# A change to a kernel

A Trainium2 kernel in Tile for eight cores. Each change is traced through the code before it is run; then its result is given, and at the end why.

## The inputs

From the reference program:

~~~python
kernel_name = 'mk_adj_resnorm_d2_adj_r2_6adcec'
_drawn_inputs = setup_float32
def setup_float32(seed: int=0):
    np.random.seed(seed)
    _w = jnp.asarray
    def _rec_inputs():
        import jax
        import jax.numpy as jnp
        _gk = jax.random.key(0)
        x = -0.0002928 + 1 * jax.random.normal(jax.random.fold_in(_gk, 1), (8192, 128), jnp.float32)
        _a = jax.random.bernoulli(jax.random.fold_in(_gk, 2), 0.000488281, (8192, 8192))
        _a = jnp.logical_or(_a, jnp.eye(8192, dtype=bool))
        _af = _a.astype(jnp.float32)
        _af = _af * jax.random.uniform(jax.random.fold_in(_gk, 3), (8192, 8192), jnp.float32, 0.05, 6.10351e-05)
        adj = _af
        return (x, adj)
    x, adj = _rec_inputs()
    def _L0_gnn_setup():
        import jax, jax.numpy as jnp
        import numpy as np
        N_NODES = 8192
        D_FEAT = 128
        key = jax.random.key(0)
        k1, k2, k3, k4 = jax.random.split(key, 4)
        X = jax.random.normal(k1, (N_NODES, D_FEAT), dtype=jnp.float32)
        A_hat = jax.random.uniform(k2, (N_NODES, N_NODES), dtype=jnp.float32) / N_NODES
        w = jax.random.uniform(k3, (N_NODES,), dtype=jnp.float32)
        W_agg = jax.random.normal(k4, (D_FEAT, D_FEAT), dtype=jnp.float32) / np.sqrt(D_FEAT)
        return {'X': X, 'A_hat': A_hat, 'w': w, 'W_agg': W_agg}
    _L0_gnn_all = _L0_gnn_setup()
    _L0_gnn_in = {k: v for k, v in _L0_gnn_all.items() if k in ('w', 'W_agg')}
    del _L0_gnn_all
    def _L1_gnn_setup():
        import jax, jax.numpy as jnp
        import numpy as np
        N = 8192
        F_IN = 128
        F_OUT = 128
        EPS = 0.0001
        key = jax.random.key(0)
        k1, k2, k3 = jax.random.split(key, 3)
        features = jax.random.normal(k1, (N, F_IN), dtype=jnp.float32)
        adj = jax.random.uniform(k2, (N, N), dtype=jnp.float32)
        limit = float(np.sqrt(6.0 / (F_IN + F_OUT)))
        weight = jax.random.uniform(k3, (F_IN, F_OUT), dtype=jnp.float32, minval=-limit, maxval=limit)
        return {'features': features, 'adj': adj, 'weight': weight}
    _L1_gnn_all = _L1_gnn_setup()
    _L1_gnn_in = {k: v for k, v in _L1_gnn_all.items() if k in ('weight',)}
    del _L1_gnn_all
    return {'x': x, 'adj': adj, 'L0_gnn_w': _L0_gnn_in['w'], 'L0_gnn_W_agg': _L0_gnn_in['W_agg'], 'L1_gnn_weight': _L1_gnn_in['weight']}
def setup_float32(seed=0):
    import zlib
    import numpy as np
    out = dict(_drawn_inputs(seed))
    spreads = {}
    factors = {}
    for name, (base, spread) in spreads.items():
        noise = np.random.default_rng([zlib.crc32(name.encode()), seed]).standard_normal(out[name].shape)
        drawn = base * np.exp(spread * noise) if base else spread * noise
        out[name] = jnp.asarray(drawn.astype(out[name].dtype))
    for name, factor in factors.items():
        out[name] = (out[name] * factor).astype(out[name].dtype)
    return out
def setup_inputs():
    return {k: jnp.asarray(v).astype(jnp.bfloat16) for k, v in setup_float32(0).items()}
~~~

## The kernel

This version passes the check below.

~~~python
from contextlib import ExitStack
import concourse.bass as bass
from concourse import mybir
from concourse.libnrt import PhysicalAddress, logical_to_physical_core_id
F32 = mybir.dt.float32
BF16 = mybir.dt.bfloat16
ACTF = mybir.ActivationFunctionType
ALU = mybir.AluOpType
ENG = mybir.EngineType
NB = 4
NK = 8
NR = 8
P = 128
NSTAGE = 7
def input_shard_spec():
    return {
        "adj": (("core_a", "core_b", "hbm"), None),
        "L0_gnn_w": (("core_a", "core_b", "hbm"),),
    }
class Plan:
    def __init__(self, ahead):
        self.tasks = {}
        self.ahead = ahead
    def add(self, name, eng, dur, deps=(), prio=0, lat=0.0, emit=None):
        self.tasks[name] = dict(eng=eng, dur=dur, deps=list(deps), prio=prio, lat=lat, emit=emit, n=len(self.tasks))
    def order(self):
        done, start, free = {}, {}, {}
        left = dict(self.tasks)
        while left:
            best = {}
            for name, t in left.items():
                if any(d not in done for d in t["deps"]):
                    continue
                ready = max([done[d] for d in t["deps"]], default=0.0)
                if t["eng"] == "dma" and t["prio"] and next(n for n in left if left[n]["eng"] == "dma" and left[n]["prio"]) != name:
                    continue
                best.setdefault(t["eng"], []).append((ready, name))
            pick = None
            for eng, c in best.items():
                f = free.get(eng, 0.0)
                s = max(f, min(r for r, _ in c))
                seen = s
                if eng in self.ahead:
                    urgent = [(left[n]["prio"], max(f, r)) for r, n in c if left[n]["prio"] <= 0 and r <= s + self.ahead[eng]]
                    if urgent:
                        seen = s = min(urgent)[1]
                    else:
                        seen = s + self.ahead[eng]
                name = min((n for r, n in c if r <= s), key=lambda n: (left[n]["prio"], left[n]["n"]))
                if pick is None or (seen, left[name]["n"]) < pick[:2]:
                    pick = (seen, left[name]["n"], name, s)
            name, s = pick[2:]
            t = left.pop(name)
            start[name] = s
            free[t["eng"]] = s + t["dur"]
            done[name] = s + t["dur"] + t["lat"]
        return sorted(start, key=lambda n: (start[n], self.tasks[n]["n"])), start
def kernel(tc, ins, outs):
    nc = tc.nc
    x, adj, wv, W0, W1 = (ins[k] for k in ("x", "adj", "L0_gnn_w", "L0_gnn_W_agg", "L1_gnn_weight"))
    out = outs[0]
    pid = nc.scalar.partition_id()
    x_k = x[:, :].rearrange("(r p e) d -> p r (e d)", r=NR, p=P, e=NK)
    w_k = wv[:].rearrange("(p e) -> p e", p=P, e=NK)
    a_k = adj[:, :].rearrange("(qq ii e) (r q c) -> e qq q ii r c", qq=4, ii=32, e=NK, r=NR, q=4, c=256)
    o_k = out[:, :].rearrange("(r p e) d -> p r e d", r=NR, p=P, e=NK)
    with ExitStack() as es:
        const = es.enter_context(tc.tile_pool(name="const", bufs=1))
        stage = es.enter_context(tc.tile_pool(name="stage", bufs=NSTAGE))
        work = es.enter_context(tc.tile_pool(name="work", bufs=2))
        ps0 = es.enter_context(tc.tile_pool(name="ps0", bufs=2, space=bass.MemoryType.PSUM))
        ps1 = es.enter_context(tc.tile_pool(name="ps1", bufs=1, space=bass.MemoryType.PSUM))
        psw = es.enter_context(tc.tile_pool(name="psw", bufs=2, space=bass.MemoryType.PSUM))
        Xs = const.tile([P, NR, NK, P], BF16, name="Xs")
        Xf = Xs[:].rearrange("p r e d -> p (r e d)")
        X1 = const.tile([P, NK, NR, P], BF16, name="X1")
        At = [const.tile([P, 32, 2, 4, 32], F32, name=f"At{b}") for b in range(NB)]
        w0 = const.tile([P, P], BF16, name="w0")
        w1 = const.tile([P, P], BF16, name="w1")
        w1l = const.tile([P, P], BF16, name="w1l")
        w1e = const.tile([P, P + 1], BF16, name="w1e")
        xo = const.tile([P, NK, P], BF16, name="xo")
        wl = const.tile([P, NK], BF16, name="wl")
        sg = const.tile([P, NK], F32, name="sg")
        sc = const.tile([P, NK], F32, name="sc")
        sel = const.tile([P, 1], F32, name="sel")
        eps = const.tile([P, 1], F32, name="eps")
        dmy = const.tile([P, 1], F32, name="dmy")
        wrm = const.tile([P, 4 * P], BF16, name="wrm")
        x1o = const.tile([P, NK, P], BF16, name="x1o")
        snd = [const.tile([P, P], BF16, name=f"snd{k}") for k in range(NK)]
        osd = [const.tile([P, 2, P], BF16, name=f"osd{b}") for b in range(NB)]
        acc1 = [ps1.tile([P, 2, P], F32, name=f"acc1_{k}") for k in range(NB)]
        nc.vector.memset(eps[:], 1e-5)
        nc.vector.memset(wrm[:], 0.0)
        for k in range(NK):
            nc.gpsimd.memset(snd[k][:, P - 1:P], 1.0)
        nc.gpsimd.iota(sel[:], pattern=[[0, 1]], base=-(P - 1), channel_multiplier=1, allow_small_or_imprecise_dtypes=True)
        nc.gpsimd.dma_start(out=wl[:], in_=w_k)
        nc.gpsimd.dma_start(out=w0[:], in_=W0[:, :])
        cc = es.enter_context(tc.collective(
            replica_groups=[list(range(8))], shared_outs=[X1[:], Xs[:]], sems=2 * NK + 3))
        es.enter_context(tc.manual_schedule(engines={ENG.PE, ENG.DVE, ENG.Activation}))
        def consts():
            nc.scalar.activation(sg[:], wl[:], ACTF.Sigmoid)
            nc.scalar.activation(dmy[:], eps[:], ACTF.Sqrt)
            nc.vector.tensor_scalar(sc[:], sg[:], -1.0, 2.0, op0=ALU.mult, op1=ALU.add)
        def late_consts():
            nc.gpsimd.dma_start(out=w1[:], in_=W1[:, :])
            nc.gpsimd.dma_start(out=w1l[:], in_=W1[P - 1:P, :].broadcast_to([P, P]))
            nc.gpsimd.tensor_sub(w1e[:, :P], w1[:], w1l[:])
            nc.gpsimd.tensor_scalar(w1e[:, P:], sel[:], 0.0, None, op0=ALU.is_equal)
        def moving(b):
            return At[b][:].rearrange("p t c a i -> p t (c a i)").bitcast(BF16).rearrange("p t (i two) -> p t i two", two=2)
        T = {}
        def half(me, j):
            r = 4 * (me % 2) + 2 * j
            return slice(r, r + 2)
        def load_x():
            for arm in tc.SwitchCoreId([ENG.SP]):
                for j in range(2):
                    rr = half(arm.logical % NR, j)
                    nc.sync.dma_start(out=Xs[:, rr].rearrange("p r e d -> p r (e d)"), in_=x_k[:, rr])
        def send_x():
            for arm in tc.SwitchCoreId([ENG.Pool]):
                me = arm.logical % NR
                phys = logical_to_physical_core_id(arm.logical - me + (me ^ 1), arm.node_id_4)
                pa = PhysicalAddress.from_phys(phys, node_id=arm.node_id_4)
                assert arm.pa.phys // 2 == phys // 2
                for j in range(2):
                    part = Xs[:, half(me, j)].rearrange("p r e d -> p (r e d)")
                    cc.remote_dma_fused([bass.RemoteDMATransfer(
                        srcs=[bass.Src(part)],
                        dsts=[bass.Dst(part, rid=pa.rid, pnc=pa.pnc, write_sem=cc.sems[2 * NK + 1 + j].sem)],
                        dma_engine_mask=0xffff)])
            for j in range(2):
                cc.wait_inc(cc.sems[2 * NK + 1 + j], 16, acquire=[Xs[:, 2 * j:2 * j + 2], Xs[:, 4 + 2 * j:6 + 2 * j]])
        def own_x(e0, e1):
            nc.scalar.copy(xo[:, e0:e1].rearrange("p e d -> p (e d)"),
                           Xs[:, bass.ds(pid, 1), e0:e1].rearrange("p r e d -> p (r e d)"))
        def load_a(k, qq):
            st = T["st", k, qq] = stage.tile([P, NR, 256], BF16, name="st")
            for q in range(4):
                nc.sync.dma_start(out=st[32 * q:32 * q + 32], in_=a_k[k, qq, q])
        def transpose(k, qq, h):
            nc.vector.transpose(
                At[k // 2][:, 16 * h:16 * h + 16, k % 2, qq].rearrange("p (r b) i -> p r b i", b=NB),
                T["st", k, qq][:, 4 * h:4 * h + 4].rearrange("p r c -> p (r c)").bitcast(F32).rearrange(
                    "p (r jj b) -> p r b jj", r=4, b=NB))
        def l0(k, h, rs):
            if ("acc", k) not in T:
                T["acc", k] = ps0.tile([P, 8, 64], F32, name="acc0")
            acc = T["acc", k]
            Ab = moving(k // 2)
            c0 = (k % 2) * P + 64 * h
            for r in rs:
                for e in range(NK):
                    nc.tensor.matmul(acc[:, h], Xs[:, r, e], Ab[:, r * 4 + e // 2, c0:c0 + 64, e % 2],
                                     start=(r == 0 and e == 0 and h == 0),
                                     stop=(r == NR - 1 and e == NK - 1), skip_group_check=True)
        def copy0(k):
            y = T["y", k] = work.tile([P, P], BF16, name="y0")
            nc.scalar.copy(y[:], T["acc", k][:, 0:2].rearrange("p h i -> p (h i)"))
        def mmz0(k):
            z = T["z", k] = psw.tile([P, 4 * P], F32, name="z")
            nc.tensor.matmul(z[:, :P], T["y", k][:], w0[:], start=True, stop=True)
        def relu0(k):
            t = T["t", k] = work.tile([P, P], F32, name="t0")
            nc.scalar.activation(t[:], T["z", k][:, :P], ACTF.Relu, scale=sg[:, k:k + 1])
        def stats(h, key, p0=0, p1=P):
            tag = str(key[0])
            st = work.tile([P, 6], F32, name=f"bs{tag}")
            mv = work.tile([P, 2], F32, name=f"mv{tag}")
            nc.vector.bn_stats(st[p0:p1], h[p0:p1])
            nc.vector.bn_aggr(mv[p0:p1], st[p0:p1])
            T[key] = [h, mv]
        def root(key, p0=0, p1=P):
            sd = work.tile([P, 1], F32, name=f"sd{key[0]}")
            nc.scalar.activation(sd[p0:p1], T[key][1][p0:p1, 1:2], ACTF.Sqrt, bias=eps[p0:p1])
            T[key].append(sd)
        def normal(dst, w, key, p0=0, p1=P):
            h, mv, sd = T[key]
            rs = work.tile([P, 1], F32, name=f"rs{key[0]}")
            nc.vector.reciprocal(rs[p0:p1], sd[p0:p1])
            nc.vector.tensor_scalar(dst, h[p0:p1, :w], mv[p0:p1, 0:1], rs[p0:p1], op0=ALU.subtract, op1=ALU.mult)
            T[key].append(rs)
        def ln0(k):
            h_ = work.tile([P, P], F32, name="h0")
            nc.vector.scalar_tensor_tensor(h_[:], xo[:, k], sc[:, k:k + 1], T["t", k][:], op0=ALU.mult, op1=ALU.add)
            stats(h_, (0, k))
        def exch(k):
            h_, mv, sd, rs = T[0, k]
            inc = cc.remote_dma_broadcast_einops(X1[:, k], snd[k][:], remote_sem=cc.sems[k], repeat="R p d -> S p R d")
            nc.gpsimd.tensor_scalar(x1o[:, k], h_[:], mv[:, 0:1], rs[:], op0=ALU.subtract, op1=ALU.mult)
            cc.wait_inc(cc.sems[k], inc, acquire=[X1[:, k]])
        A = lambda n, h: (n, acc1[n][:, h])
        pieces = [(i, 0, P, A(i % 4, i // 4)) for i in range(NK - 1)]
        pieces += [(NK - 1, 0, 64, A(3, 1)), (NK - 1, 64, P, A(1, 0))]
        NI = len(pieces)
        started = set()
        def l1(k, n, a):
            i, p0, p1, (bank, acc) = pieces[n]
            Ab = moving(i // 2)
            c0 = (i % 2) * P
            bank = (bank, n == NI - 1)
            for r in range(NR):
                nc.tensor.matmul(acc[:, a:a + 64], X1[:, k, r], Ab[:, r * 4 + k // 2, c0 + a:c0 + a + 64, k % 2],
                                 start=bank not in started, stop=k == NK - 1 and r == NR - 1, skip_group_check=True)
                started.add(bank)
        def copy1(n):
            i, p0, p1, (_, acc) = pieces[n]
            if ("y1", i) not in T:
                T["y1", i] = work.tile([P, P], BF16, name="y1")
                if p1 < P:
                    nc.scalar.copy(T["y1", i][:, p1:], wrm[:, p1:P])
            nc.scalar.copy(T["y1", i][:, p0:p1], acc[:, p0:p1])
        def mmz1(n):
            i = pieces[n][0]
            z = T["z1", n] = psw.tile([P, 4 * P], F32, name="z")
            nc.tensor.matmul(z[:, :P + 1], T["y1", i][:], w1e[:], start=True, stop=True)
        def recip1(n):
            _, p0, p1, _ = pieces[n]
            rr = T["rr", n] = work.tile([P, 1], F32, name="rr")
            nc.vector.reciprocal(rr[p0:p1], T["z1", n][p0:p1, P:P + 1])
        def relu1(n):
            _, p0, p1, _ = pieces[n]
            t = T["t1", n] = work.tile([P, P], F32, name="t1")
            nc.scalar.activation(t[p0:p1], T["z1", n][p0:p1, :P], ACTF.Relu, scale=T["rr", n][p0:p1])
        def ln1(n):
            i, p0, p1, _ = pieces[n]
            h_ = work.tile([P, P], F32, name="h1")
            nc.vector.scalar_tensor_tensor(h_[p0:p1], T["t1", n][p0:p1], 1e-4, x1o[p0:p1, i], op0=ALU.add, op1=ALU.add)
            stats(h_, (1, n), p0, p1)
        def store(n):
            i, p0, p1, _ = pieces[n]
            b, c = i // 2, i % 2
            if b < NB - 1:
                if c == 0:
                    return
                Ost = Xf[:, 2048 * b:2048 * b + 2048].rearrange("p (r c d) -> p r c d", r=NR, c=2)
                inc = cc.remote_dma_broadcast_einops(Ost, osd[b][:], remote_sem=cc.sems[NK + n], repeat="R p c d -> S p R c d")
                cc.wait_inc(cc.sems[NK + n], inc, acquire=[Ost])
                nc.sync.dma_start(out=o_k[:, :, 2 * b:2 * b + 2].rearrange("p r e d -> p r (e d)"),
                                  in_=Ost.rearrange("p r c d -> p r (c d)"))
                return
            Ost = Xf[:, 2048 * b:2048 * b + 2048].rearrange("p (r c d) -> p r c d", r=NR, c=2)
            mine = Ost[p0:p1, :, c]
            inc = cc.remote_dma_broadcast_einops(mine, osd[b][p0:p1, c], remote_sem=cc.sems[NK + n], repeat="R p d -> S p R d")
            cc.wait_inc(cc.sems[NK + n], inc, acquire=[mine])
            if c == 1:
                for a in range(p0, p1, 32):
                    nc.sync.dma_start(out=o_k[a:a + 32, :, 2 * b:2 * b + 2].rearrange("p r e d -> p r (e d)"),
                                      in_=Ost[a:a + 32].rearrange("p r c d -> p r (c d)"))
        def warm(n):
            for _ in range(n):
                nc.tensor.matmul(acc1[3][:].rearrange("p a i -> p (a i)"), wrm[:, :P], wrm[:, :2 * P], start=True, stop=True)
        load_x()
        send_x()
        warm(64)
        pl = Plan({"dve": 0.45, "pe": 0.05})
        halves = [(k, qq) for k in range(NK) for qq in range(4)]
        loads = [("A", n) for n in range(32)]
        small = {("A", 2): 0.04}
        pl.add("start", "dma", 1.15 + 3.2)
        for j in range(4):
            pl.add(("X", j), "p2p", 7.0 if j == 0 else 1.0 if j == 2 else 0.0)
        for ld in loads:
            deps = [("T", ld[1] - NSTAGE, 1)] if ld[0] == "A" and ld[1] >= NSTAGE else []
            for q in range(3):
                pl.add(ld + (q,), "dma", 0.397 + small.get(ld, 0), deps, prio=1)
            emit = lambda kq=halves[ld[1]]: load_a(*kq)
            pl.add(ld, "dma", 0.397 + small.get(ld, 0), deps, prio=1, lat=1.0)
            pl.add(("I",) + ld, "sp", 0.1, deps, emit=emit)
        pl.add("C", "dve", 0.1, [("X", 0)], emit=consts)
        for j, (e0, e1) in enumerate(((0, 1), (1, 4), (4, 8))):
            pl.add(("O", j), "act", 0.15 + 0.13 * (e1 - e0), [("X", g) for g in range(4)], prio=j, emit=lambda e0=e0, e1=e1: own_x(e0, e1))
        pl.add("W", "pool", 2.0, [("x", 1)], emit=late_consts)
        for n, (k, qq) in enumerate(halves):
            for h in range(2):
                pl.add(("T", n, h), "dve", 0.61, [("A", n)], prio=1, lat=0.12, emit=lambda k=k, qq=qq, h=h: transpose(k, qq, h))
        for k in range(NK):
            for h in range(2):
                for g in range(4):
                    td = [("T", 4 * k + 2 * h + a, c) for c in range(2) for a in range(2) if c <= g // 2 or k == 0]
                    if k == 0:
                        pl.add(("M", k, h, g), "pe", 0.53, td + [("X", g)], prio=1,
                               emit=lambda k=k, h=h, g=g: l0(k, h, [g, g + 4]))
                    elif g % 2:
                        pl.add(("M", k, h, g), "pe", 1.06, td, prio=1,
                               emit=lambda k=k, h=h, g=g: l0(k, h, range(2 * g - 2, 2 * g + 2)))
            md = [m for m in pl.tasks if m[0] == "M" and m[1] == k]
            pl.add(("c0", k), "act", 0.36, md, lat=0.18, emit=lambda k=k: copy0(k))
            pl.add(("z0", k), "pe", 0.07, [("c0", k)], lat=0.2, emit=lambda k=k: mmz0(k))
            pl.add(("r0", k), "act", 0.25, [("z0", k), "C"], lat=0.2, emit=lambda k=k: relu0(k))
            pl.add(("n0", k), "dve", 0.8, [("r0", k), ("O", 0 if k < 1 else 1 if k < 4 else 2)], lat=0.2, emit=lambda k=k: ln0(k))
            pl.add(("q0", k), "act", 0.19, [("n0", k)], lat=0.14, emit=lambda k=k: root((0, k)))
            pl.add(("e0", k), "dve", 0.46, [("q0", k)], lat=0.0, emit=lambda k=k: normal(snd[k][:, :P - 1], P - 1, (0, k)))
            pl.add(("x", k), "pool", 0.1, [("e0", k)], lat=1.4, emit=lambda k=k: exch(k))
            pl.add(("d", k), "dma", 0.73, [("x", k)], lat=0.55, prio=0)
            for n, (i, p0, p1, _) in enumerate(pieces):
                for a in range(p0, p1, 64):
                    pl.add(("L", k, n, a), "pe", 0.265, [("d", k)] + [("T", 4 * i + a // 32 + c, 1) for c in range(2)],
                           prio=2 + n + k / 100, emit=lambda k=k, n=n, a=a: l1(k, n, a))
        for n, (i, p0, p1, _) in enumerate(pieces):
            dst = osd[i // 2][p0:p1, i % 2]
            pl.add(("c1", n), "act", 0.36, [("L", k, n, a) for k in range(NK) for a in range(p0, p1, 64)], lat=0.18, emit=lambda n=n: copy1(n))
            pl.add(("z1", n), "pe", 0.07, [("c1", n)] + ([("b1", n - 2)] if n >= 2 else []), lat=0.1, emit=lambda n=n: mmz1(n))
            pl.add(("a1", n), "dve", 0.1, [("z1", n), "W"], lat=0.1, emit=lambda n=n: recip1(n))
            pl.add(("b1", n), "act", 0.25, [("a1", n)], lat=0.2, emit=lambda n=n: relu1(n))
            pl.add(("n1", n), "dve", 0.75, [("b1", n)], lat=0.2, emit=lambda n=n: ln1(n))
            pl.add(("q1", n), "act", 0.19, [("n1", n)], lat=0.14, emit=lambda n=n, p0=p0, p1=p1: root((1, n), p0, p1))
            pl.add(("e1", n), "dve", 0.46, [("q1", n)], lat=0.0,
                   emit=lambda n=n, p0=p0, p1=p1, dst=dst: normal(dst, P, (1, n), p0, p1))
            pl.add(("s", n), "pool", 0.5, [("e1", n)], lat=2.0, emit=lambda n=n: store(n))
        for t in ("c1", "z1", "a1", "b1", "n1", "q1", "e1"):
            pl.tasks[t, NI - 1]["prio"] = -1
        seq, start = pl.order()
        pe_free = None
        for name in seq:
            t = pl.tasks[name]
            if t["eng"] == "pe":
                if pe_free is not None and start[name] - pe_free > 1.0:
                    warm(int((start[name] - pe_free - 0.3) / 0.131))
                pe_free = start[name] + t["dur"]
            if pl.tasks[name]["emit"]:
                pl.tasks[name]["emit"]()
~~~

## The check

Each version is built for the chip and then run in the instruction-level simulator with its race detector on. The run must end, and the outputs must be finite and agree with the reference within bounds. A version can fail by a data race, a semaphore race, a deadlock, NaN or inf, wrong values, a read of memory that it has not written, or a refusal by the build. The simulator fills memory that was never written with NaN and refuses most reads of bytes that still belong to an earlier tile. Tile gives a tile its slot at its first write; tiles of one tag take their slots in the order in which the code first writes them, while other ready work may be reordered; a deadlock over slots is found when the kernel is built. The race detector takes semaphore waits and drains, with what follows from them, as order. Queue order serves between TensorE's matmuls and transposes, except in the row-tile case below; on another engine it does not order a compute instruction's write after an earlier compute instruction's read, whatever the distance. It also counts as data races, when nothing orders them, two engines on one PSUM bank and 32-partition quadrant, reads included; two matmuls from different row tiles of one tiling mode into one bank and quadrant; and two Pool instructions in which different Q7 cores both read or both write the same 16 partitions, the cores being counted from each operand's start partition. A wait on an engine's compute instruction covers its earlier compute instructions. Most reads of SBUF or PSUM bytes last written under another tensor's name are refused, padding included.

## Change 1, to the kernel above

~~~diff
--- before.py
+++ after.py
@@ -132,9 +132,9 @@
                     cc.remote_dma_fused([bass.RemoteDMATransfer(
                         srcs=[bass.Src(part)],
                         dsts=[bass.Dst(part, rid=pa.rid, pnc=pa.pnc, write_sem=cc.sems[2 * NK + 1 + j].sem)],
-                        dma_engine_mask=0xffff)])
+                        dma_engine_mask=0xff << 8 * j)])
             for j in range(2):
-                cc.wait_inc(cc.sems[2 * NK + 1 + j], 16, acquire=[Xs[:, 2 * j:2 * j + 2], Xs[:, 4 + 2 * j:6 + 2 * j]])
+                cc.wait_inc(cc.sems[2 * NK + 1 + j], 8, acquire=[Xs[:, 2 * j:2 * j + 2], Xs[:, 4 + 2 * j:6 + 2 * j]])
         def own_x(e0, e1):
             nc.scalar.copy(xo[:, e0:e1].rearrange("p e d -> p (e d)"),
                            Xs[:, bass.ds(pid, 1), e0:e1].rearrange("p r e d -> p (r e d)"))
~~~

### Trace

1. Hunk one: in `send_x`, `dma_engine_mask=0xffff` becomes `0xff << 8 * j`. Python binds `*` tighter than `<<`, so j=0 gives 0x00ff and j=1 gives 0xff00. It touches the two fused remote DMAs that write the peer's Xs, and semaphores `cc.sems[17]` and `cc.sems[18]`. Hunk two: the wait on each of those falls from 16 to 8. The acquire lists, shapes, tags and PSUM are untouched.

2. Values of the mask by hand. For j=0 engines 0..7, popcount 8; for j=1 engines 8..15, popcount 8. The sets are disjoint and together cover the 16 SDMA engines. Both fit in 16 bits.

3. Does the semaphore reach 8, and does 8 mean that all data landed? In the passing code the mask had 16 bits and the wait was 16. The Trainium skill's DMA page says that each participating engine's last descriptor posts a strongly ordered +1 after that engine's data. It also says that SWDGE posts from all 16 engines whatever the shape, and that HWDGE makes up 16 − k at once. Those statements are for ordinary DMA copies; the call here is `remote_dma_fused` with an explicit engine mask, and its increment rule is not printed. Two readings follow: one increment per masked engine, total 8, or a fixed total of 16.

4. Under the second reading the wait for 8 would pass with half the increments, which would be a race or a partial read. Under the first, 8 is the full count. The passing code's literal 16 equals both the popcount of 0xffff and the fixed total, so it does not separate them. The argument is named an engine mask, and a raw remote write's semaphore is posted by the engines that carry the descriptors; an engine outside the mask has no descriptor to post from. The printed lines therefore lean towards 8, though the builder's code is left out.

5. Can the data be divided over 8 engines? Each part is `Xs[:, half(me, j)]`, shape [128, 2*8*128] = [128, 2048] bf16, 4096 bytes per partition. 128 partitions over 8 engines is 16 each, against 8 each before. Both divide evenly. No descriptor count comes near 65,535.

6. Does each semaphore receive from one sender only? Core `me` writes to `me ^ 1` with `cc.sems[17 + j]`. The peer is a pair, so each core receives exactly one transfer on sem 17 and one on sem 18. No second increment can satisfy either wait, so no two in-flight DMAs share a semaphore. `sems=2 * NK + 3` = 19 covers indices 0..18; stores use NK+n up to 16. No collision.

7. Do the acquired regions match what lands? For an even core, `half(me, 0)` is rows 0:2 and `half(me, 1)` is 2:4, sent to the odd peer. The even core receives from odd `me`: j=0 rows 4:6, j=1 rows 6:8. The j=0 wait acquires 0:2 and 4:6; j=1 acquires 2:4 and 6:8. That covers the local load and the arrival for both parities. The sources are loaded by `load_x` with the same `half`.

8. Did the old mask give order between the two transfers that is now lost? With 16 shared engines, j=1 descriptors queued behind j=0. Now they run side by side. They write disjoint rows and raise different semaphores; matmuls of group g take `l0(k, h, [g, g + 4])`, so g=0,1 need the j=0 wait and g=2,3 the j=1 wait, each acquired separately. `own_x` slices Xs by `bass.ds(pid, 1)` over all rows, which overlaps both acquires. No consumer relied on the order between transfers.

9. Later traffic: `exch` and `store` use `remote_dma_broadcast_einops` with their own semaphores and the returned `inc`; the mask is not shared. `store` writes into Xf = Xs bytes on the peers, long after all l0 matmuls; the X transfers' arrival is consumed before any `exch`. The sender's read of its own Xs is complete once the peer's wait has its full count, as in the version before, if step 3's first reading holds. The plan's `("X", j)` durations are only order hints and are unchanged; with PE in fixed order all waits still resolve.

10. Cross-core conditions: no crossbar DMA transpose is issued; `nc.vector.transpose` is VectorE. So the remote-write hang condition on the skill's debugging page does not arise.

11. Weighing: operands, shapes and regions agree; mask popcount and wait agree as a pair. The riskiest access is the l0 matmul's read of the peer's half of Xs, closed by `cc.wait_inc(cc.sems[2 * NK + 1 + j], 8, acquire=[...])` if the increment is one per masked engine. The remaining risk is a fixed 16 (semaphore race or early read) or a builder refusal of a partial mask. The forecast is a pass.

Verdict before the run: it passes the check (chance of passing: 77 in 100).

### Result

The version passed the check.

## Why change 1 passed

A near version deadlocked:

~~~text
concourse.bass_interp.DeadlockException: Deadlock detected!
 Core 1 deadlocked waiting for Sem142 (Activation_88), sem=1 is_ge 7 in instruction I-2574
 Core 1 deadlocked waiting for Sem121 (DVE_88), sem=16 is_ge 20 in instruction I-2586
~~~

From that version to this one:

~~~diff
--- before.py
+++ after.py
@@ -135,5 +135,5 @@
                         dma_engine_mask=0xff << 8 * j)])
             for j in range(2):
-                cc.wait_inc(cc.sems[2 * NK + 1 + j], 16, acquire=[Xs[:, 2 * j:2 * j + 2], Xs[:, 4 + 2 * j:6 + 2 * j]])
+                cc.wait_inc(cc.sems[2 * NK + 1 + j], 8, acquire=[Xs[:, 2 * j:2 * j + 2], Xs[:, 4 + 2 * j:6 + 2 * j]])
         def own_x(e0, e1):
             nc.scalar.copy(xo[:, e0:e1].rearrange("p e d -> p (e d)"),
~~~

The place most likely to break is the pairing of the mask with the announced count. `dma_engine_mask=0xff << 8 * j` gives 0x00ff and 0xff00, eight engines each. The sole sender to a core's `cc.sems[2 * NK + 1 + j]` is its pair core `me ^ 1`, so the run behaves as one increment per masked engine: eight in all. `cc.wait_inc(cc.sems[2 * NK + 1 + j], 8, acquire=[...])` announces that count. The call executes nothing itself; this core's later reads of the acquired Xs rows wait for the count.

The near version has the same masks and still announces 16. Its message shows core 1 stuck on Activation and DVE semaphores. Those are likely downstream: readers of Xs (`own_x`, the `l0` matmuls) wait for a 16 that never comes, and work depending on them stalls. The message does not name the X semaphore itself.

The rule that decides is that the announced count must equal what the masked engines post. It comes from the two runs, and agrees with the skill's account that each participating engine's last descriptor adds 1 after its data. The acquired rows, 0:2 with 4:6 and 2:4 with 6:8, cover what either parity loads and receives.

On a chip. No chip run of this version is shown, and a pass in the simulator leaves that open.

The trace in hindsight. The forecast was right. Step 3 set out the deciding question and step 4 leaned the right way, on a guess: the increment rule of `remote_dma_fused` is not printed. The two runs settle that doubt: 16 never arrives and 8 suffices, so a fixed total of 16 is ruled out, as is a refusal of the partial mask.

Step 8 is false at "g=2,3 the j=1 wait": `l0(k, h, [g, g + 4])` with g=2 reads rows 2 and 6, g=3 rows 3 and 7, which is true for k=0 only; for later k the call is `range(2 * g - 2, 2 * g + 2)`, so g=1 reads rows 0 to 3 and g=3 rows 4 to 7, each needing both waits. The conclusion stands.

To carry over. When a change narrows `dma_engine_mask` on a fused remote DMA, recount the mask's set bits and check that the count in the receiver's `cc.wait_inc` equals the increments its one sender now posts.
